# A change to a kernel

A Trainium2 kernel in Tile for eight cores. Each change is traced through the code before it is run; then its result is given, and at the end why.

## The inputs

From the reference program:

~~~python
kernel_name = 'mk_decoder_postln_d1_seqx_r2_0cd444'
~~~

The reference program's inputs, by name, type and shape, before any split over the cores:

~~~text
x: bfloat16 [8, 512, 512]
ctx_1024: bfloat16 [8, 512, 512]
L0_attn_W: bfloat16 [512, 1536]
L0_xattn_Wq: bfloat16 [512, 1024]
L0_xattn_bq: bfloat16 [1024]
L0_xattn_Wk: bfloat16 [512, 1024]
L0_xattn_bk: bfloat16 [1024]
L0_xattn_Wv: bfloat16 [512, 1024]
L0_xattn_bv: bfloat16 [1024]
L0_xattn_Wo: bfloat16 [1024, 512]
L0_xattn_bo: bfloat16 [512]
L0_ffn_cond: bfloat16 [4, 2048, 256]
L0_ffn_mask: bfloat16 [4, 2048]
L0_ffn_W_shared: bfloat16 [512, 512]
L0_ffn_W_expert: bfloat16 [512, 512]
L0_ffn_W_gate: bfloat16 [512, 7]
L0_ffn_bias: bfloat16 [512]
~~~

## The kernel

This version passes the check below.

~~~python
import contextlib
import numpy as np
import concourse.bass as bass
import concourse.tile as tile
from concourse import mybir
from concourse.libnrt import PhysicalAddress, get_dma_mask_from_physical, logical_to_physical_core_id
BF = mybir.dt.bfloat16
F32 = mybir.dt.float32
AF = mybir.ActivationFunctionType
ALU = mybir.AluOpType
PSUM = bass.MemoryType.PSUM
ET = mybir.EngineType
S = 512
D = 512
H = 16
DK = 64
NT = 4
E1 = 7
ALL, NEAR, FAR = (1, 8), (1, 4), (4, 8)
PIECES = (
    ((ALL, 0, 128),),
    ((ALL, 0, 128),),
    ((FAR, 0, 32), (NEAR, 0, 128), (FAR, 32, 80), (FAR, 80, 128)),
    (((1, 2), 0, 128), (FAR, 0, 48), ((2, 4), 0, 128), (FAR, 48, 96), (FAR, 96, 128)),
)
RLO = 1e-30
RHI = 1e25
SC1 = float(1.0 / np.sqrt(512.0))
SC2 = float(1.0 / np.sqrt(8.0))
def batch_of(rank):
    return (rank >> 1 & 1) * 4 + (rank >> 2 & 1) * 2 + (rank & 1)
def input_shard_spec():
    return {
        "x": (("core_b", "core_a", "hbm"), None, None),
        "ctx_1024": (("core_b", "core_a", "hbm"), None, None),
        "L0_ffn_W_shared": (("core_a", "core_b", "hbm"), None),
        "L0_ffn_W_expert": (("core_a", "core_b", "hbm"), None),
    }
def kernel(tc, ins, outs):
    nc = tc.nc
    out = outs[0]
    x_d, ctx_d = ins["x"], ins["ctx_1024"]
    nc.scalar.preload_act_table_set("natural_log_exp_and_others")
    with (
        tc.tile_pool(name="cst", bufs=1) as cst,
        tc.tile_pool(name="wk", bufs=2) as wk,
        tc.tile_pool(name="sm", bufs=4) as sm,
        tc.tile_pool(name="ps", bufs=2, space=PSUM) as ps,
        tc.manual_schedule(engines={ET.PE}),
        contextlib.ExitStack() as es_,
    ):
        xT = cst.tile([128, 4, S], BF, name="xT")
        cT = cst.tile([128, 4, S], BF, name="cT")
        xs = cst.tile([128, NT, D], BF, name="xs")
        wvs = cst.tile([128, 4, D], BF, name="wvs")
        wqT = cst.tile([128, 4, 256], BF, name="wqT")
        wkT = cst.tile([128, 4, 128], BF, name="wkT")
        mine = cst.tile([128, 2, 128], BF, name="mine")
        mall = cst.tile([128, 8, 2, 128], BF, name="mall")
        fmine = cst.tile([128, 2, 4, 64], BF, name="fmine")
        fall = cst.tile([128, 8, 2, 4, 64], BF, name="fall")
        wq = cst.tile([128, 4, H * DK], BF, name="wq")
        wk_ = cst.tile([128, 4, H * DK], BF, name="wk_")
        wv = cst.tile([128, 4, H * DK], BF, name="wv")
        wo = cst.tile([128, 8, D], BF, name="wo")
        wg = cst.tile([128, 4, 8], BF, name="wg")
        bqk = cst.tile([16, 128], BF, name="bqk")
        bv = cst.tile([128, H * DK], BF, name="bv")
        bo = cst.tile([128, D], BF, name="bo")
        bf_ = cst.tile([128, D], BF, name="bf_")
        def rows(t):
            return t.rearrange("(a p) f -> p a f", p=128)
        es_m = contextlib.ExitStack()
        es_m.enter_context(tc.manual_schedule(engines={ET.Pool, ET.SP, ET.Activation}))
        w_d = ins["L0_attn_W"]
        wr = rows(w_d[:, :])
        wkr_d = rows(ins["L0_xattn_Wk"][:, :])
        for hs in (slice(0, 256), slice(256, 512)):
            nc.sync.dma_start_transpose(out=xT[:, :, hs], in_=x_d[0][hs, :])
        chunks = ((0,), (1,), (2, 3))
        for cs in chunks:
            nc.scalar.dma_start(out=wvs[:, cs[0]:cs[-1] + 1, :], in_=wr[:, cs[0]:cs[-1] + 1, 2 * D:])
        nc.sync.dma_start_transpose(out=cT[:], in_=ctx_d[0])
        pid = nc.sync.partition_id()
        nc.scalar.copy(wk_[0:1, 0, 0:1], xT[0:1, 0, 256:257])
        for c in (0, 2):
            nc.scalar.dma_start(out=wk_[:, c:c + 2, 0:256], in_=wkr_d[:, c:c + 2, 0:256])
        nc.scalar.dma_start(out=wk_[:, :, 256:512], in_=wkr_d[:, :, 256:512])
        wv_d = rows(ins["L0_xattn_Wv"][:, :])
        nc.scalar.dma_start(out=wv[:, :, 0:512], in_=wv_d[:, :, 0:512])
        warm = wk.tile([128, 512], BF, name="ex")
        nc.vector.memset(warm[:], 0.0)
        identf = cst.tile([128, 128], F32, name="identf")
        ident = cst.tile([128, 128], BF, name="ident")
        nc.gpsimd.memset(identf[:], 1.0)
        nc.gpsimd.affine_select(
            out=identf[:], in_=identf[:], compare_op=ALU.is_equal, fill=0.0,
            base=0, pattern=[[-1, 128]], channel_multiplier=1,
        )
        nc.vector.tensor_copy(ident[:], identf[:])
        ones = cst.tile([128, 1], BF, name="ones")
        nc.vector.memset(ones[:], 1.0)
        nc.vector.memset(wg[:, :, E1:], 0.0)
        pad = cst.tile([128, 8], BF, name="pad")
        nc.vector.memset(pad[:], 0.0)
        nc.vector.memset(pad[:, E1:], -1e30)
        eps = cst.tile([128, 1], F32, name="eps")
        nc.vector.memset(eps[:], 1e-5)
        mhalf = cst.tile([128, 1], F32, name="mhalf")
        nc.vector.memset(mhalf[:], -0.5)
        V = cst.tile([128, NT, H, DK + 1], BF, name="V")
        nc.gpsimd.memset(V[:, :, :, DK:DK + 1], 1.0)
        nc.gpsimd.dma_start(out=bqk[0:8, :], in_=ins["L0_xattn_bq"][:].rearrange("(a p) -> a p", p=128))
        nc.gpsimd.dma_start(out=bqk[8:16, :], in_=ins["L0_xattn_bk"][:].rearrange("(a p) -> a p", p=128))
        nc.sync.dma_start_transpose(out=wkT[:], in_=w_d[bass.ds((pid // 2) * 128, 128), D:2 * D])
        nc.sync.dma_start_transpose(out=wqT[:], in_=w_d[bass.ds((pid % 2) * 256, 256), 0:D])
        nc.sync.dma_start(out=wv[:, :, 512:], in_=wv_d[:, :, 512:])
        for i, nm in enumerate(("L0_ffn_W_shared", "L0_ffn_W_expert")):
            nc.sync.dma_start_transpose(out=fmine[:, i], in_=ins[nm][:, :])
        def after(t):
            nc.gpsimd.memset(t, 0.0)
        for i, t in enumerate((xT, cT, wkT, wqT, fmine[:, 0], fmine[:, 1])):
            nc.gpsimd.tensor_copy(mall[:, 0, 0, i:i + 1], t[:, 0, t.shape[-1] - 1:])
        cm = es_m.enter_context(tc.collective(replica_groups=[list(range(8))], shared_outs=[mall[:]], sems=1))
        nc.sync.dma_start(out=bv[:], in_=ins["L0_xattn_bv"][:].unsqueeze(0).to_broadcast([128, H * DK]))
        nc.sync.dma_start(out=wk_[:, :, 512:], in_=wkr_d[:, :, 512:])
        vcopy = nc.vector.tensor_copy
        scopy = nc.scalar.copy
        mm = nc.tensor.matmul
        def bank(nm, tag="mm", shape=(128, 512), dt=F32):
            return ps.tile(list(shape), dt, name=nm, tag=tag, bufs=2)
        pw = bank("pw", "sT", (128, 2, 512))[:, 0, :]
        for i in range(7):
            mm(pw, warm[:, 0:128], warm[:], start=True, stop=True)
        gT = cst.tile([128, 4, S], BF, name="gT")
        v = cst.tile([128, NT, D], BF, name="v")
        pvs = [bank("pj", tag) for tag in ("mm", "mm", "ov", "ov")]
        for cs, ts in ((0, 1), (0, 1)), ((0, 1), (2, 3)), ((2, 3), range(NT)):
            for t in ts:
                for c in cs:
                    mm(pvs[t][:], xT[:, c, t * 128:(t + 1) * 128], wvs[:, c, :], start=(c == 0), stop=(c == 3))
        for t in range(NT):
            (vcopy if t % 2 else scopy)(v[:, t, :], pvs[t][:])
        bT = cst.tile([128, 16], F32, name="bT")
        def biases():
            pb = bank("pb", "ov", (128, 16), BF)
            nc.tensor.transpose(pb[:], bqk[:], ident[0:16, 0:16])
            vcopy(bT[:], pb[:])
        pT = cst.tile([128, NT, S], BF, name="pT")
        def product():
            pm = bank("pm", "mm", (128, 2, 128))
            for c in range(2):
                for n in range(4):
                    mm(pm[:, c, :], wqT[:, n, c * 128:(c + 1) * 128], wkT[:, n, :], start=(n == 0), stop=(n == 3))
            vcopy(mine[:], pm[:])
            inc = cm.remote_dma_broadcast_einops(
                mall[:].rearrange("p r c j -> p r (c j)"), mine[:].rearrange("p c j -> p (c j)"),
                remote_sem=cm.sems[0], repeat="R p f -> S p R f")
            after(xs[0:1, 0, 0:1])
            cm.wait_inc(cm.sems[0], inc, acquire=[mall[:]])
            nc.sync.dma_start(out=xs[:], in_=rows(x_d[0]))
            nc.sync.dma_start(out=bo[:], in_=ins["L0_xattn_bo"][:].unsqueeze(0).to_broadcast([128, D]))
            nc.sync.dma_start(out=wq[:], in_=rows(ins["L0_xattn_Wq"][:, :]))
            nc.sync.dma_start(out=wo[:], in_=rows(ins["L0_xattn_Wo"][:, :]))
            nc.sync.dma_start(out=wg[:, :, 0:E1], in_=rows(ins["L0_ffn_W_gate"][:, :]))
            nc.sync.dma_start(out=bf_[:], in_=ins["L0_ffn_bias"][:].unsqueeze(0).to_broadcast([128, D]))
            es_m.close()
        def proj_g(mp):
            pm = bank("pj", "sT", (128, 2, 512))
            for i in range(2):
                m = mp * 2 + i
                for c in range(4):
                    mm(pm[:, i, :], mall[:, 2 * m + c // 2, c % 2, :], xT[:, c, :], start=(c == 0), stop=(c == 3))
            scopy(gT[:, mp * 2, :], pm[:, 0, :])
            vcopy(gT[:, mp * 2 + 1, :], pm[:, 1, :])
        def self_scores(i, kt):
            n = (kt + 1) * 128
            pm = bank("ss", "mm" if i % 2 else "ov")
            for c in range(4):
                mm(pm[:, 0:n], xT[:, c, kt * 128:n], gT[:, c, 0:n], start=(c == 0), stop=(c == 3))
            ex = wk.tile([128, 512], BF, name="ex")
            nc.scalar.activation(ex[:, 0:n], pm[:, 0:n], AF.Exp, scale=SC1)
            nc.vector.scalar_tensor_tensor(
                out=pT[:, kt, 0:n], in0=pm[:, 0:n], scalar=0.0, in1=ex[:, 0:n], op0=ALU.not_equal, op1=ALU.mult)
            nc.gpsimd.affine_select(
                out=pT[:, kt, kt * 128:n], in_=pT[:, kt, kt * 128:n], compare_op=ALU.is_ge, fill=0.0,
                base=0, pattern=[[-1, 128]], channel_multiplier=1)
        def ln_stats(z):
            st = sm.tile([128, 6], F32, name="st")
            nc.vector.bn_stats(st[:], z)
            mv = sm.tile([128, 2], F32, name="mv")
            nc.vector.bn_aggr(mv[:], st[:])
            return mv
        def ln_apply(z, mv, rs, dst):
            nc.vector.tensor_scalar(dst, z, mv[:, 0:1], rs[:], op0=ALU.subtract, op1=ALU.mult)
        def ln_apply_act(z, mv, rs, dst):
            nm = sm.tile([128, 1], F32, name="nm")
            nc.scalar.mul(nm[:], mv[:, 0:1], -1.0)
            nc.scalar.mul(nm[:], nm[:], rs[:])
            nc.scalar.activation(dst, z, AF.Identity, bias=nm[:], scale=rs[:])
        def rstd_act(mv):
            rs = sm.tile([128, 1], F32, name="rs")
            nc.scalar.activation(rs[:], mv[:, 1:2], AF.Ln, bias=eps[:])
            nc.scalar.activation(rs[:], rs[:], AF.Exp, scale=-0.5)
            return rs
        def layernorm(z, dst, act=False, app=None):
            mv = ln_stats(z)
            if act:
                ln_apply(z, mv, rstd_act(mv), dst)
                return
            rs = sm.tile([128, 1], F32, name="rs")
            nc.vector.tensor_scalar(rs[:], mv[:, 1:2], 1e-5, None, op0=ALU.add)
            nc.gpsimd.tensor_tensor(rs[:], rs[:], mhalf[:], op=ALU.pow)
            if app is None:
                ln_apply(z, mv, rs, dst)
            else:
                app.tensor_scalar(dst, z, mv[:, 0:1], rs[:], op0=ALU.subtract, op1=ALU.mult)
        def transpose_rows(src, dst, tag, copy):
            pt = bank("pt", tag, (128, 4, 128), BF)
            for c in range(4):
                nc.tensor.transpose(pt[:, c, :], src[:, c * 128:(c + 1) * 128], ident[:])
            if copy is None:
                scopy(dst[:, 0:2, :], pt[:, 0:2, :])
                vcopy(dst[:, 2:4, :], pt[:, 2:4, :])
            else:
                copy(dst, pt[:])
        st_ = {}
        RL = cst.tile([128, NT + NT * H], F32, name="RL")
        x1 = cst.tile([128, NT, D], BF, name="x1")
        x1b = cst.tile([128, NT, D], BF, name="x1b")
        x1T = cst.tile([128, 4, S], BF, name="x1T")
        KT = cst.tile([128, 8, S], BF, name="KT")
        QT = cst.tile([128, 8, S], BF, name="QT")
        def projT(dst, w, src, jp, boff, part=None, cut=(0, S), pm=None, evac=True):
            if pm is None:
                pm = st_.pop(("T", boff, jp), None) or bank("pj", "sT", (128, 2, 512))
            if part == 0:
                st_["T", boff, jp] = pm
            both = range(2) if part is None else (part,)
            lo, hi = cut
            for i, cs in (((i, range(4)) for i in both) if evac is True else ((0, (0, 1)), (1, (0, 1)), (0, (2, 3)), (1, (2, 3)))):
                j = jp * 2 + i
                for c in cs:
                    mm(pm[:, i, lo:hi], w[:, c, j * 128:(j + 1) * 128], src[:, c, lo:hi], start=(c == 0), stop=(c == 3))
            if evac is not True:
                evac()
            for i in both:
                j = jp * 2 + i
                nc.scalar.activation(dst[:, j, :], pm[:, i, :], AF.Identity, bias=bT[:, boff + j:boff + j + 1])
        def projV(t, part=None, cs=range(4)):
            if part != 1 and cs[0] == 0:
                st_["V", t] = bank("pj", "sT", (128, 2, 512))
            pm = st_["V", t]
            for h in range(2) if part is None else (part,):
                for c in cs:
                    mm(pm[:, h, :], cT[:, c, t * 128:(t + 1) * 128], wv[:, c, h * 512:(h + 1) * 512], start=(c == 0), stop=(c == 3))
            if part != 0 and cs[-1] == 3:
                nc.vector.tensor_tensor(
                    V[:, t, :, 0:DK], pm[:].rearrange("p b (h d) -> p (b h) d", d=DK),
                    bv[:].rearrange("p (h d) -> p h d", d=DK), op=ALU.add)
        def self_mm(t):
            po = bank("po", "mm")
            pl = bank("pl", "ov", (128, 1))
            for kt in range(t, NT):
                blk = pT[:, kt, t * 128:(t + 1) * 128]
                mm(po[:], blk, v[:, kt, :], start=(kt == t), stop=(kt == NT - 1))
                mm(pl[:], blk, ones[:], start=(kt == t), stop=(kt == NT - 1))
            return po, pl
        def bn(z):
            st = sm.tile([128, 6], F32, name="st")
            nc.vector.bn_stats(st[:], z[:])
            return st
        def ln_aggr(st):
            mv = sm.tile([128, 2], F32, name="mv")
            nc.vector.bn_aggr(mv[:], st[:])
            return mv
        def self_rl(t, pl):
            rl = RL[:, t:t + 1]
            nc.vector.reciprocal(rl, pl[:])
            return rl
        def self_z(t, po, pl):
            return self_zz(t, po, self_rl(t, pl))
        def self_zz(t, po, rl):
            z = wk.tile([128, 512], F32, name="z0", bufs=4)
            nc.vector.scalar_tensor_tensor(out=z[:], in0=po[:], scalar=rl, in1=xs[:, t, :], op0=ALU.mult, op1=ALU.add)
            return z
        def add_bo(t):
            nc.gpsimd.tensor_tensor(x1b[:, t, :], x1[:, t, :], bo[:], op=ALU.add)
        def tr1(t):
            transpose_rows(x1[:, t, :], x1T[:, :, t * 128:(t + 1) * 128], "mm" if t else "ov", scopy)
        gath = cst.tile([128, NT, 8, D], BF, name="gath")
        projT(KT, wk_, cT, 0, 8, evac=biases)
        projT(KT, wk_, cT, 1, 8)
        product()
        projV(0)
        projV(1)
        projV(2)
        proj_g(0)
        proj_g(1)
        projT(KT, wk_, cT, 2, 8, 0)
        for i, kt in enumerate((3, 2, 1, 0)):
            self_scores(i, kt)
        projT(KT, wk_, cT, 2, 8, 1)
        def mmQ(j, lo, hi):
            if ("Q", j) not in st_:
                st_["Q", j] = bank("pj", "sT", (128, 2, 512))[:, 0, :] if j == 0 else bank("pq", "ov" if j == 3 else "mm")[:]
            pm = st_["Q", j]
            for c in range(4):
                mm(pm[:, lo:hi], wq[:, c, j * 128:(j + 1) * 128], x1T[:, c, lo:hi], start=(c == 0), stop=(c == 3))
        def evacQ(j, act=False):
            pm = st_.pop(("Q", j))
            b = bT[:, j:j + 1]
            if act:
                nc.scalar.activation(QT[:, j, :], pm, AF.Identity, bias=b)
            else:
                nc.vector.tensor_scalar(QT[:, j, :], pm, b, None, op0=ALU.add)
        def projQ1(j):
            mmQ(j, 0, S)
            evacQ(j)
        with tc.manual_schedule(engines={ET.Pool, ET.DVE, ET.Activation}):
            p3 = self_mm(3)
            z3 = self_z(3, *p3)
            p2 = self_mm(2)
            rl2 = self_rl(2, p2[1])
            st3 = bn(z3)
            projT(KT, wk_, cT, 3, 8, 0)
            z2 = self_zz(2, p2[0], rl2)
            mv3 = ln_aggr(st3)
            rs3 = rstd_act(mv3)
            nc.gpsimd.tensor_scalar(x1[:, 3, :], z3[:], mv3[:, 0:1], rs3[:], op0=ALU.subtract, op1=ALU.mult)
            p1 = self_mm(1)
            rl1 = self_rl(1, p1[1])
            st2 = bn(z2)
            projT(KT, wk_, cT, 3, 8, 1)
            z1 = self_zz(1, p1[0], rl1)
            mv2 = ln_aggr(st2)
            nm2 = sm.tile([128, 1], F32, name="nm")
            rs2 = rstd_act(mv2)
            nc.scalar.mul(nm2[:], mv2[:, 0:1], -1.0)
            nc.scalar.mul(nm2[:], nm2[:], rs2[:])
            st1 = bn(z1)
            p0 = self_mm(0)
            mv1 = ln_aggr(st1)
            rs1 = sm.tile([128, 1], F32, name="rs")
            nc.scalar.activation(rs1[:], mv1[:, 1:2], AF.Ln, bias=eps[:])
            nc.scalar.activation(x1[:, 2, :], z2[:], AF.Identity, bias=nm2[:], scale=rs2[:])
            nc.scalar.activation(rs1[:], rs1[:], AF.Exp, scale=-0.5)
            z0 = self_z(0, *p0)
            st0 = bn(z0)
            ln_apply(z1[:], mv1, rs1, x1[:, 1, :])
            mv0 = ln_aggr(st0)
            projV(3, 0)
            tr1(3)
            projV(3, 1, (0,))
            tr1(2)
            rs0 = sm.tile([128, 1], F32, name="rs")
            nc.scalar.activation(rs0[:], mv0[:, 1:2], AF.Ln, bias=eps[:])
            projV(3, 1, (1, 2))
            tr1(1)
            nc.scalar.activation(rs0[:], rs0[:], AF.Exp, scale=-0.5)
            ln_apply(z0[:], mv0, rs0, x1[:, 0, :])
            for t in range(NT):
                add_bo(t)
            projV(3, 1, (3,))
            mmQ(0, 256, S)
            mmQ(1, 256, S)
            mmQ(0, 128, 256)
            tr1(0)
            mmQ(1, 128, 256)
            mmQ(2, 128, S)
            for j in range(3):
                mmQ(j, 0, 128)
                evacQ(j, j == 0)
            mmQ(3, 128, S)
        x2 = cst.tile([128, NT, D], BF, name="x2")
        yo = cst.tile([128, NT, D], BF, name="yo")
        sums = cst.tile([128, 8, NT + NT * H], F32, name="sums")
        nc.gpsimd.tensor_copy(sums[:, 0, 0:1], x1b[:, 0, 0:1])
        for t in range(NT):
            nc.gpsimd.tensor_copy(gath[:, t, 0, 0:1], x1b[:, t, 0:1])
        cc = es_.enter_context(tc.collective(
            replica_groups=[list(range(8))], shared_outs=[gath[:], sums[:], fall[:]], sems=2 + sum(map(len, PIECES))))
        inc = cc.remote_dma_broadcast_einops(
            fall[:].rearrange("p r s c j -> p r (s c j)"), fmine[:].rearrange("p s c j -> p (s c j)"),
            remote_sem=cc.sems[1], repeat="R p f -> S p R f")
        cc.wait_inc(cc.sems[1], inc, acquire=[fall[:]])
        def scores(qt, g):
            qs = slice(qt * 128, (qt + 1) * 128)
            ts = [bank("sT", "sT", (128, 2, NT, 128)) for _ in range(2)]
            pts = []
            for jj in range(2):
                j = g * 2 + jj
                for kt in range(NT):
                    for a in range(2):
                        pa = slice(a * 64, a * 64 + 64)
                        mm(ts[jj][:, a, kt, :], KT[pa, j, kt * 128:(kt + 1) * 128], QT[pa, j, qs], start=True, stop=True)
                p2 = wk.tile([128, 2, NT, 128], BF, name="pT2", bufs=4)
                nc.scalar.activation(p2[:], ts[jj][:], AF.Exp, scale=SC2)
                pts.append(p2)
            st_[qt, g] = pts
        def pv(qt, g):
            pts = st_.pop((qt, g))
            po = bank("po4", "ov", (128, 4, DK + 1))
            for jj in range(2):
                j = g * 2 + jj
                for a in range(2):
                    for kt in range(NT):
                        mm(po[:, jj * 2 + a, :], pts[jj][:, a, kt, :], V[:, kt, 2 * j + a, :], start=(kt == 0), stop=(kt == NT - 1))
            norm_heads(qt, g, po)
        def norm_heads(qt, g, po):
            i = NT + (qt * 4 + g) * 4
            rl = RL[:, i:i + 4]
            nc.vector.reciprocal(rl, po[:, :, DK])
            on = wk.tile([128, 4, DK], BF, name="on")
            nc.vector.tensor_tensor(on[:], po[:, :, 0:DK], rl.unsqueeze(2).to_broadcast([128, 4, DK]), op=ALU.mult)
            st_["on", qt, g] = on
        def otr(qt, g, copy=None):
            on = st_.pop(("on", qt, g))
            pt = bank("pt2", "ov", (128, 2, 128), BF)
            for i in range(2):
                nc.tensor.transpose(pt[:, i, :], on[:, 2 * i:2 * i + 2, :].rearrange("p a d -> p (a d)"), ident[:])
            oT = wk.tile([128, 2, 128], BF, name="oT")
            (copy or vcopy)(oT[:], pt[:])
            st_["oT", qt, g] = oT
        def wom(qt, g, resid=False):
            if g == 0:
                st_["zo", qt] = bank("zo")
                if resid:
                    mm(st_["zo", qt][:], ident[:], x1b[:, qt, :], start=True, stop=False)
            for i in range(2):
                wom_i(qt, g, i, g == 0 and not resid)
        def wom_i(qt, g, i, first=False):
            oT = st_["oT", qt, g]
            mm(st_["zo", qt][:], oT[:, i, :], wo[:, g * 2 + i, :], start=(first and i == 0), stop=(g == 3 and i == 1))
        def ln2(qt, resid=False):
            zo = st_.pop(("zo", qt))
            if resid:
                layernorm(zo[:], x2[:, qt, :])
            else:
                z = wk.tile([128, 512], F32, name="z")
                nc.vector.tensor_tensor(z[:], zo[:], x1b[:, qt, :], op=ALU.add)
                layernorm(z[:], x2[:, qt, :])
                x2b = wk.tile([128, 512], BF, name="x2b")
                nc.gpsimd.tensor_tensor(x2b[:], x2[:, qt, :], bf_[:], op=ALU.add)
                st_["x2b", qt] = x2b
        def ffn_t(qt, copy=vcopy, tag="mm"):
            x2T = wk.tile([128, 4, 128], BF, name="x2T")
            transpose_rows(x2[:, qt, :], x2T[:], tag, copy)
            return x2T
        def gate_mm(x2T, tag="ov"):
            pg = bank("pg", tag, (128, 8))
            mm(pg[:], ident[:], pad[:], start=True, stop=False)
            for c in range(4):
                mm(pg[:], x2T[:, c, :], wg[:, c, :], start=False, stop=(c == 3))
            return pg
        def gate_top(pg):
            return gate_exp(gate_max(pg))
        def gate_max(pg):
            g8 = sm.tile([128, 8], F32, name="g8")
            nc.vector.max(g8[:], pg[:])
            return g8
        def gate_exp(g8):
            ng = sm.tile([128, 1], F32, name="ng")
            nc.vector.tensor_scalar(ng[:], g8[:, 0:1], -1.0, None, op0=ALU.mult)
            e2 = sm.tile([128, 2], F32, name="e2")
            es = sm.tile([128, 1], F32, name="es")
            nc.scalar.activation(e2[:], g8[:, 0:2], AF.Exp, bias=ng[:], accum_out=es[:])
            return e2, es
        def gate_w(e2, es):
            return gate_sum(e2, gate_recip(es))
        def gate_recip(es):
            er = sm.tile([128, 1], F32, name="er")
            nc.vector.reciprocal(er[:], es[:])
            return er
        def gate_sum(e2, er):
            w2 = sm.tile([128, 2], F32, name="w2")
            ws = sm.tile([128, 1], F32, name="ws")
            nc.vector.tensor_scalar(w2[:], e2[:], er[:], None, op0=ALU.mult, op1=ALU.add, accum_out=ws[:])
            return ws
        def lin(p, x2T, w, first=True):
            for c in range(4):
                mm(p[:], x2T[:, c, :], w[:, :, c, :], start=(c == 0 and first), stop=(c == 3))
        def residual(p, qt):
            mm(p[:], ident[:], bf_[:], start=True, stop=False)
            mm(p[:], ident[:], x2[:, qt, :], start=False, stop=False)
        def moe(pex, ws, z1):
            z3 = wk.tile([128, 512], F32, name="z3")
            nc.vector.scalar_tensor_tensor(out=z3[:], in0=pex[:], scalar=ws[:], in1=z1[:], op0=ALU.mult, op1=ALU.add)
            return z3
        def ffn_a(qt):
            st_["x2T", qt] = ffn_t(qt, scopy)
        def ffn_b(qt):
            x2T = st_["x2T", qt]
            pg = gate_mm(x2T)
            psh = bank("psh")
            lin(psh, x2T, fall[:, :, 0])
            ws = gate_w(*gate_top(pg))
            z1 = wk.tile([128, 512], F32, name="z1")
            nc.vector.tensor_tensor(z1[:], psh[:], st_.pop(("x2b", qt))[:], op=ALU.add)
            st_["z1", qt] = (z1, ws)
        def ffn_c(qt, both=range(2)):
            if both[0] == 0:
                st_["pex", qt] = bank("pex")
            pex = st_["pex", qt]
            for h in both:
                for c in range(4):
                    mm(pex[:, h * 256:h * 256 + 256], st_["x2T", qt][:, c, :], fall[:, 4 * h:4 * h + 4, 1, c, :],
                       start=(c == 0), stop=(c == 3))
            if both[-1] == 1:
                z1, ws = st_.pop(("z1", qt))
                st_["z3", qt] = moe(pex, ws, z1)
        def ffn_d(qt):
            layernorm(st_.pop(("z3", qt))[:], yo[:, qt, :], app=nc.gpsimd)
        def put(qt):
            nc.sync.dma_start(out=out[:, qt * 128:(qt + 1) * 128, :].rearrange("b p f -> p b f"), in_=gath[:, qt])
        def deliver(qt, eng2=None):
            lo = 2 + sum(map(len, PIECES[:qt]))
            recv = cc.sems[lo:lo + len(PIECES[qt])]
            eng2 = eng2 or nc.sync
            engines = [ET.Pool, ET.SP] + ([ET.Activation] if eng2 is nc.scalar else [])
            for arm in tc.SwitchCoreId(engines, n=256):
                node = int(arm) // 128
                rank = arm.logical % 8
                phys = [logical_to_physical_core_id(arm.logical - rank + r, node, trn_type="TRN2") for r in range(8)]
                masks = [get_dma_mask_from_physical(p, phys[0]) for p in phys]
                dst = PhysicalAddress.from_phys(phys[0])
                if rank:
                    bt = batch_of(rank)
                    for sem, ((lb, hb), a, b) in zip(recv, PIECES[qt]):
                        if lb <= bt < hb:
                            cc.remote_dma(
                                gath[a:b, qt, bt, :], yo[a:b, qt, :], remote_sem=sem,
                                pid=dst.pnc, routing_id=dst.rid, dma_engine_mask=masks[rank])
                    continue
                eng2.dma_start(out=out[0, qt * 128:(qt + 1) * 128, :], in_=yo[:, qt, :])
                for sem, ((lb, hb), a, b) in zip(recv, PIECES[qt]):
                    inc = sum(masks[r].bit_count() for r in range(8) if lb <= batch_of(r) < hb)
                    cc.wait_inc(sem, inc, acquire=[gath[a:b, qt, lb:hb]])
                for i, ((lb, hb), a, b) in enumerate(PIECES[qt]):
                    (nc.sync if i % 2 == 0 else eng2).dma_start(
                        out=out[lb:hb, qt * 128 + a:qt * 128 + b, :].rearrange("b p f -> p b f"),
                        in_=gath[a:b, qt, lb:hb])
        N = NT * 4
        def step(f, i):
            if 0 <= i < N:
                f(*divmod(i, 4))
        def check():
            recv = cc.sems[0]
            inc = cc.remote_dma_broadcast_einops(sums[:], RL[:], remote_sem=recv, repeat="R p f -> S p R f")
            cc.wait_inc(recv, inc, acquire=[sums[:]])
        def verdict_1():
            ok = wk.tile([128, 8, NT + NT * H], BF, name="pT2", bufs=4)
            nc.vector.tensor_scalar(ok[:], sums[:], RHI, None, op0=ALU.is_lt)
            return ok
        def verdict_2(ok):
            nc.vector.scalar_tensor_tensor(
                out=ok[:], in0=sums[:], scalar=RLO, in1=ok[:], op0=ALU.is_gt, op1=ALU.mult)
        def verdict_3(ok):
            good = sm.tile([128, 1], BF, name="good")
            nc.vector.tensor_reduce(good[:], ok[:], axis=mybir.AxisListType.XY, op=ALU.min)
            pf = bank("pf", "ov", (1, 1))
            mm(pf[:], good[:], ones[:], start=True, stop=True)
            return pf
        def verdict_4(pf):
            bad = sm.tile([1, 1], mybir.dt.int32, name="bad")
            nc.vector.tensor_scalar(bad[:], pf[:], -1.0, 128.0, op0=ALU.mult, op1=ALU.add)
            return bad
        def projQ2(js, lo, hi):
            pm = bank("pq", "mm", (128, len(js), hi - lo))
            for i, j in enumerate(js):
                for c in range(4):
                    mm(pm[:, i, :], wq[:, c, j * 128:(j + 1) * 128], x1T[:, c, lo:hi], start=(c == 0), stop=(c == 3))
            for i, j in enumerate(js):
                nc.vector.tensor_scalar(QT[:, j, lo:hi], pm[:, i, :], bT[:, j:j + 1], None, op0=ALU.add)
        QP = {
            0: [((4, 5), 0, 256)], 1: [((6, 7), 0, 256)], 2: [((4, 5), 256, 384), ((4,), 384, 512)],
            3: [((5,), 384, 512)], 4: [((6,), 256, 384)], 5: [((7,), 256, 384)], 6: [((6,), 384, 512)], 7: [((7,), 384, 512)],
        }
        es_.enter_context(tc.manual_schedule(engines={ET.SP}))
        for b in range(N - 1):
            step(scores, b)
            if b == 0:
                mmQ(3, 0, 128)
                evacQ(3)
            for piece in QP.get(b, ()):
                projQ2(*piece)
            i = b - 3
            step(wom, i)
            step(otr, b - 2)
            step(pv, b - 1)
            if i >= 0 and i % 4 == 3:
                ln2(i // 4)
            if b in (8, 12):
                ffn_a(b // 4 - 2)
            if b in (9, 13):
                ffn_b(b // 4 - 2)
            if b == 10:
                ffn_c(0, (0,))
            if b == 14:
                ffn_c(1)
                ffn_d(1)
            if b == 11:
                ffn_c(0, (1,))
                ffn_d(0)
                deliver(0)
        halves = (slice(0, 256), slice(256, 512))
        with tc.manual_schedule(engines={ET.DVE, ET.Activation}):
            zo = [None, None]
            def wom3(gi, both=range(2)):
                for h in both:
                    if gi == 0:
                        zo[h] = bank("zo", "mm", (128, 256))
                        mm(zo[h][:], ident[:], x1b[:, 3, halves[h]], start=True, stop=False)
                    mm(zo[h][:], st_["oT", 3, gi // 2][:, gi % 2, :], wo[:, gi, halves[h]], start=False, stop=(gi == 7))
            scores(3, 3)
            wom3(0, (0,))
            wom3(1, (0,))
            otr(3, 1)
            pv(3, 2)
            wom3(0, (1,))
            wom3(1, (1,))
            xT2 = ffn_t(2, scopy, "sT")
            pv(3, 3)
            check()
            otr(3, 2, scopy)
            wom3(2)
            pg2 = gate_mm(xT2, "sT")
            wom3(3)
            otr(3, 3)
            deliver(1)
            g8 = gate_max(pg2)
            g2 = gate_exp(g8)
            wom3(4)
            wom3(5)
            st = sm.tile([128, 2, 6], F32, name="st2")
            for h in range(2):
                wom3(6, (h,))
                wom3(7, (h,))
                nc.vector.bn_stats(st[:, h, :], zo[h][:])
            er2 = gate_recip(g2[1])
            mv = ln_aggr(st)
            ws2 = gate_sum(g2[0], er2)
            ok = verdict_1()
            rs = rstd_act(mv)
            psh2 = bank("psh2", "sT")
            mm(psh2[:], ident[:], st_.pop(("x2b", 2))[:], start=True, stop=False)
            lin(psh2, xT2, fall[:, :, 0], False)
            pex2 = bank("pex2", "sT")
            lin(pex2, xT2, fall[:, :, 1])
            z12 = wk.tile([128, 512], F32, name="z1")
            scopy(z12[:], psh2[:])
            xT3 = wk.tile([128, 4, 128], BF, name="x2T")
            psh3 = bank("psh3", "sT")
            for h, hs in enumerate(halves):
                ln_apply(zo[h][:], mv, rs, x2[:, 3, hs])
                pt = bank("pt", "mm", (128, 2, 128), BF)
                for i in range(2):
                    nc.tensor.transpose(pt[:, i, :], x2[:, 3, (2 * h + i) * 128:(2 * h + i + 1) * 128], ident[:])
                scopy(xT3[:, 2 * h:2 * h + 2, :], pt[:])
            residual(psh3, 3)
            z32 = moe(pex2, ws2, z12)
            pg3 = gate_mm(xT3)
            lin(psh3, xT3, fall[:, :, 0], False)
            st2 = sm.tile([128, 6], F32, name="st")
            nc.vector.bn_stats(st2[:], z32[:])
            g8 = gate_max(pg3)
            mv2 = ln_aggr(st2)
            rs2 = rstd_act(mv2)
            g3 = gate_exp(g8)
            verdict_2(ok)
            ln_apply(z32[:], mv2, rs2, yo[:, 2, :])
            ws3 = gate_w(*g3)
            z13 = wk.tile([128, 512], F32, name="z1")
            scopy(z13[:, halves[0]], psh3[:, halves[0]])
            scopy(z13[:, halves[1]], psh3[:, halves[1]])
            deliver(2)
            z33 = wk.tile([128, 512], F32, name="z3")
            st4 = sm.tile([128, 2, 6], F32, name="st2")
            for h, hs in enumerate(halves):
                pex3 = bank("pex3", "mm", (128, 256))
                for c in range(4):
                    mm(pex3[:], xT3[:, c, :], fall[:, 4 * h:4 * h + 4, 1, c, :], start=(c == 0), stop=(c == 3))
                nc.vector.scalar_tensor_tensor(
                    out=z33[:, hs], in0=pex3[:], scalar=ws3[:], in1=z13[:, hs], op0=ALU.mult, op1=ALU.add)
            for h, hs in enumerate(halves):
                nc.vector.bn_stats(st4[:, h, :], z33[:, hs])
            mv3 = ln_aggr(st4)
            pf = verdict_3(ok)
            rs3 = rstd_act(mv3)
            ln_apply(z33[:], mv3, rs3, yo[:, 3, :])
            bad_t = verdict_4(pf)
        deliver(3, nc.scalar)
        bad = nc.values_load(bad_t[0:1, 0:1], min_val=0, max_val=128)
        es_.close()
        def slow_self(t):
            pm = bank("s0", "sT", (128, 2, 512))
            for c in range(4):
                mm(pm[:, 0, :], gT[:, c, t * 128:(t + 1) * 128], xT[:, c, :], start=(c == 0), stop=(c == 3))
            s = wk.tile([128, 512], F32, name="z")
            nc.scalar.activation(s[:], pm[:, 0, :], AF.Copy, scale=SC1)
            keep = wk.tile([128, 512], F32, name="z1")
            nc.vector.tensor_scalar(keep[:], s[:], 0.0, None, op0=ALU.not_equal)
            nc.gpsimd.affine_select(
                out=keep[:], in_=keep[:], compare_op=ALU.is_ge, fill=0.0,
                base=-t * 128, pattern=[[1, 512]], channel_multiplier=-1)
            nc.vector.tensor_tensor(s[:], s[:], keep[:], op=ALU.mult)
            nc.vector.tensor_scalar(keep[:], keep[:], -1.0, 9e15, op0=ALU.add, op1=ALU.mult)
            nc.vector.tensor_tensor(s[:], s[:], keep[:], op=ALU.add)
            nm = sm.tile([128, 1], F32, name="ng")
            nc.vector.tensor_reduce(nm[:], s[:], axis=mybir.AxisListType.X, op=ALU.max)
            nc.vector.tensor_scalar(nm[:], nm[:], -1.0, None, op0=ALU.mult)
            p = wk.tile([128, 512], BF, name="ex")
            nc.scalar.activation(p[:], s[:], AF.Exp, bias=nm[:])
            pT_ = wk.tile([128, 4, 128], BF, name="x2T")
            transpose_rows(p[:], pT_[:], "ov", vcopy)
            po = bank("po", "mm")
            pl = bank("pl", "ov", (128, 1))
            for kt in range(NT):
                mm(po[:], pT_[:, kt, :], v[:, kt, :], start=(kt == 0), stop=(kt == NT - 1))
                mm(pl[:], pT_[:, kt, :], ones[:], start=(kt == 0), stop=(kt == NT - 1))
            rl = RL[:, t:t + 1]
            nc.vector.reciprocal(rl, pl[:])
            z = wk.tile([128, 512], F32, name="z3")
            nc.vector.scalar_tensor_tensor(out=z[:], in0=po[:], scalar=rl, in1=xs[:, t, :], op0=ALU.mult, op1=ALU.add)
            layernorm(z[:], x1[:, t, :])
            add_bo(t)
            tr1(t)
        def slow_pv(qt, g):
            qs = slice(qt * 128, (qt + 1) * 128)
            po = bank("po4", "ov", (128, 4, DK + 1))
            for jj in range(2):
                j = g * 2 + jj
                for a in range(2):
                    pa = slice(a * 64, a * 64 + 64)
                    pm = bank("s0", "sT", (128, 2, 512))
                    mm(pm[:, 0, :], QT[pa, j, qs], KT[pa, j, :], start=True, stop=True)
                    nm = sm.tile([128, 1], F32, name="ng")
                    nc.vector.tensor_reduce(nm[:], pm[:, 0, :], axis=mybir.AxisListType.X, op=ALU.max)
                    nc.vector.tensor_scalar(nm[:], nm[:], -SC2, None, op0=ALU.mult)
                    p = wk.tile([128, 512], BF, name="ex")
                    nc.scalar.activation(p[:], pm[:, 0, :], AF.Exp, bias=nm[:], scale=SC2)
                    pT_ = wk.tile([128, 4, 128], BF, name="x2T")
                    transpose_rows(p[:], pT_[:], "ov", vcopy)
                    for kt in range(NT):
                        mm(po[:, jj * 2 + a, :], pT_[:, kt, :], V[:, kt, 2 * j + a, :], start=(kt == 0), stop=(kt == NT - 1))
            norm_heads(qt, g, po)
        with tc.If(bad > 0):
            for t in range(NT):
                slow_self(t)
            for j in range(8):
                projQ1(j)
            for qt in range(NT):
                for g in range(4):
                    slow_pv(qt, g)
                    otr(qt, g)
                    wom(qt, g)
                ln2(qt)
                ffn_a(qt)
                ffn_b(qt)
                ffn_c(qt)
                ffn_d(qt)
            with tc.collective(replica_groups=[list(range(8))], shared_outs=[gath[:]], sems=1) as cc2:
                for qt in range(NT):
                    inc = cc2.remote_dma_broadcast_einops(
                        gath[:, qt], yo[:, qt, :], remote_sem=cc2.sems[0], repeat="R p f -> S p R f")
                cc2.wait_inc(cc2.sems[0], NT * inc, acquire=[gath[:]])
                for qt in range(NT):
                    swap = wk.tile([128, 2, D], BF, name="swap")
                    nc.vector.tensor_copy(swap[:], gath[:, qt, 2:4])
                    nc.vector.tensor_copy(gath[:, qt, 2:4], gath[:, qt, 4:6])
                    nc.vector.tensor_copy(gath[:, qt, 4:6], swap[:])
                    put(qt)
~~~

## The check

Each version is built for the chip and then run in the instruction-level simulator with its race detector on. The run must end, and the outputs must be finite and agree with the reference within bounds. A version can fail by a data race, a semaphore race, a deadlock, NaN or inf, wrong values, a read of memory that it has not written, or a refusal by the build. The simulator fills memory that was never written with NaN and refuses most reads of bytes that still belong to an earlier tile. Tile gives a tile its slot at its first write; tiles of one tag take their slots in the order in which the code first writes them, while other ready work may be reordered; a deadlock over slots is found when the kernel is built.

## Change 1, to the kernel above

~~~diff
--- before.py
+++ after.py
@@ -209,8 +209,7 @@
                 ln_apply(z, mv, rstd_act(mv), dst)
                 return
             rs = sm.tile([128, 1], F32, name="rs")
-            nc.vector.tensor_scalar(rs[:], mv[:, 1:2], 1e-5, None, op0=ALU.add)
-            nc.gpsimd.tensor_tensor(rs[:], rs[:], mhalf[:], op=ALU.pow)
+            nc.gpsimd.tensor_scalar(rs[:], mv[:, 1:2], 1e-5, -0.5, op0=ALU.add, op1=ALU.pow)
             if app is None:
                 ln_apply(z, mv, rs, dst)
             else:
~~~

### Trace

1. The diff has one hunk, in the `act=False` branch of `layernorm`. Two instructions go: DVE `tensor_scalar` (rs = var + 1e-5) and Pool `tensor_tensor` (rs = rs pow `mhalf`). One Pool `tensor_scalar` replaces them: in `mv[:, 1:2]`, immediates 1e-5 and -0.5, ops add then pow, out `rs[:]`. It touches `rs` and `mv` (pool `sm`, 4 slots each). `mhalf` loses its only reader. No PSUM bank, semaphore or shape changes.

2. Which calls reach the line? `ln2(qt)` takes the `else` arm of `resid` and calls `layernorm(z[:], x2[:, qt, :])`. In the main loop `i = b - 3` with `i % 4 == 3` gives b = 6, 10, 14, so qt = 0, 1, 2. `ffn_d(0)` at b = 11 and `ffn_d(1)` at b = 14 call it with `app=nc.gpsimd`. That makes five calls on the fast path. The `tc.If(bad > 0)` block adds `slow_self` four times, `ln2` four times and `ffn_d` four times; these are built even when not taken.

3. Is the new operand written before the read? `mv = ln_stats(z)` runs `nc.vector.bn_aggr(mv[:], st[:])`, which fills both columns. Column 1 is the variance, the same column that the removed DVE line read. Pool now reads what DVE wrote: Tile records that dependency from tile accesses and emits the semaphore. No stale or unwritten byte enters here.

4. Who reads `rs`? For `ln2`, `ln_apply` on DVE reads `rs[:]` and `mv[:, 0:1]`, so the edge is Pool to DVE, as it was after the old pow. For `ffn_d`, `app.tensor_scalar(...)` is on Pool and follows the new Pool write. Both are [128, 1] in the same partitions, so each Q7 core reads only its own 16 partitions; a tracked dependency covers it too.

5. Could the `rs` slot order deadlock? The first write of `rs` moves from DVE to Pool. The tag has 4 slots. On the fast path the earlier writers are rs3, rs2, rs1, rs0 on ACT; call one (b = 6) takes the fifth allocation and needs rs3 free, whose last reader is the Pool `tensor_scalar` for `x1[:, 3, :]`, long before. The middle call (qt = 1, b = 10) reuses rs1, read by `ln_apply` for z1. Call five (`ffn_d(1)`) reuses the slot of call one, read by its own `ln_apply`. The Pool manual region has closed by then, and no reader of an older slot sits behind the new Pool instruction in a forced order. No cycle appears.

6. Is `mhalf` a problem without readers? It is a `cst` tile with `bufs=1`, still written by `nc.vector.memset(mhalf[:], -0.5)`. Nothing reads unset bytes, and SBUF use does not grow.

7. Are the values right? (var + 1e-5) to the power -0.5 is the same formula, with a positive base, in fp32. Neither a NaN source nor a scale change results. PSUM is avoided as well: `mv` and `rs` are SBUF, which Pool may access.

8. Is the instruction itself legal? Pool `tensor_scalar` with two arithmetic stages occurs in this code with subtract and mult: `nc.gpsimd.tensor_scalar(x1[:, 3, :], z3[:], ...)`. The only pow in the passing file was `nc.gpsimd.tensor_tensor(rs[:], rs[:], mhalf[:], op=ALU.pow)`, the two-tensor form. No printed line uses pow in a scalar form on any engine. The Trainium skill does not say which ALU ops a Pool `tensor_scalar` accepts.

9. Does the printed code bear on that? The file keeps a [128, 1] constant tile purely to supply -0.5 as a tensor operand, splits the add onto DVE, and pays a DVE to Pool hop. A scalar pow would need neither tile nor hop. This suggests a restriction on pow as a `tensor_scalar` stage, though it does not prove one; the question stays open.

10. Weighing: dependencies, slots, bytes and arithmetic close, so races, deadlock, NaN and wrong values are unlikely. The one open access is the Pool `tensor_scalar` with `op1=ALU.pow`. If it is not an allowed form, the build refuses it before anything runs, at the first traced call. The forecast leans slightly to that refusal, with a pass as the close alternative.

Verdict before the run: the build refuses it (chance of passing: 44 in 100).

### Result

The version was refused by the build.

~~~text
AssertionError: tensor_scalar on nc.gpsimd: op0=add and op1=pow must each be one of bypass, add, subtract, mult, max, min, is_equal, is_gt, is_ge, is_le, is_lt, the Pool engine's TENSOR_SCALAR op set (neuron-cc: NCC_IXCG966 "Instruction engine check failed (Pool)"; a bit-vector op pair is a Vector-engine-only form there, NCC_IBIR766). not_equal and the bit-vector ops run on nc.vector.tensor_scalar; divide, pow, mod and abs_max on neither engine's tensor_scalar
~~~

## Trying a fix

Steps 8 to 10 found it: the message's op1=pow is the second stage of the new `nc.gpsimd.tensor_scalar` in `layernorm`; op0=add is in its list. Pow needs the printed `tensor_tensor` form with `mhalf`; the add can stay on Pool. No other printed `tensor_scalar` uses pow.

~~~diff
--- before.py
+++ after.py
@@ -210,5 +210,6 @@
                 return
             rs = sm.tile([128, 1], F32, name="rs")
-            nc.gpsimd.tensor_scalar(rs[:], mv[:, 1:2], 1e-5, -0.5, op0=ALU.add, op1=ALU.pow)
+            nc.gpsimd.tensor_scalar(rs[:], mv[:, 1:2], 1e-5, None, op0=ALU.add)
+            nc.gpsimd.tensor_tensor(rs[:], rs[:], mhalf[:], op=ALU.pow)
             if app is None:
                 ln_apply(z, mv, rs, dst)
~~~

The add is in the accepted set, and the pow returns to the form that already passed, so the refusal should go. Both instructions run on Pool over the same partitions of `rs`, a dependency that Tile tracks. No slot or PSUM bank is added, and the arithmetic is that of the passing kernel. The remaining risk is the single-stage form on Pool, printed only for DVE, or a changed order around the Pool queue; both look small. Chance of passing: 92 in 100.

The patched version passed the check.

The pass confirms that a single-stage add is accepted on Pool's `tensor_scalar` and that pow builds again as `tensor_tensor`; the patched version was not run on a chip. The patch cures the fault. It gives up the fold into one instruction and the freeing of `mhalf`, which has its reader back, but keeps the add off DVE. The code shows no other place to mend.

## Why change 1 failed

The deciding rule is the message's: both stages of a Pool `tensor_scalar` must come from its listed set, whatever the engine accepts in another instruction form. The assertion stops the build where the line is first traced, through `ln2(0)` at b = 6; dependencies and values play no part. Before the change, pow stood in the two-tensor form, with `mhalf[:]` as exponent, and that form protected these lines.

On a chip. The build refuses this version, so no program exists and nothing reaches a chip.

The trace in hindsight. The forecast was right, by a slight lean. Step 8 decided it, by finding that pow occurred only as `tensor_tensor`; step 9 then inferred a restriction from the `mhalf` tile and left it open, and the message confirms it. Its "A scalar pow would need neither tile nor hop" does not hold for the Pool form tried here: that instruction still reads `mv`, which `bn_aggr` writes on DVE, so a DVE to Pool hop remains, as step 3 says. The patched version keeps that hop too, with the add now behind it on Pool.

Step 5 is false in "The middle call (qt = 1, b = 10) reuses rs1": by its own rotation of 4 slots after rs3, rs2, rs1, rs0, call one takes rs3's slot and qt = 1, the second call, takes rs2's; rs1's falls to the third call, `ffn_d(0)` at b = 11. Its finding of no cycle does not depend on this, and the patched version, which also writes `rs` first on Pool, built and ran. The five fast-path calls recount correctly.

To carry over. When elementwise instructions are fused into one `tensor_scalar`, or one is moved to another engine, check each ALU op against the set allowed for that instruction form and engine; an op accepted in `tensor_tensor` on Pool, such as pow here, may be refused in `tensor_scalar`.
